# A change to a kernel

A Trainium2 kernel in Tile for eight cores. Each change is traced through the code before it is run; then its result is given, and at the end why.

## The inputs

From the reference program:

~~~python
kernel_name = 'mk_conv_seq_d2_conv_nchw64_1021e3'
~~~

The reference program's inputs, by name, type and shape, before any split over the cores:

~~~text
x: bfloat16 [16, 64, 64, 64]
L0_conv_conv_w1: bfloat16 [64, 64, 3, 3]
L0_conv_conv_b1: bfloat16 [64]
L0_conv_conv_w2: bfloat16 [64, 64, 3, 3]
L0_conv_conv_b2: bfloat16 [64]
L0_conv_in_proj_w: bfloat16 [64, 256]
L0_conv_conv1d_w: bfloat16 [128, 1, 4]
L0_conv_conv1d_b: bfloat16 [128]
L0_conv_x_proj_w: bfloat16 [128, 36]
L0_conv_dt_proj_w: bfloat16 [4, 128]
L0_conv_dt_proj_b: bfloat16 [128]
L0_conv_A_log: bfloat16 [128, 16]
L0_conv_D: bfloat16 [128]
L0_conv_out_proj_w: bfloat16 [128, 64]
L1_conv_w_cam: bfloat16 [64, 64]
L1_conv_w_q: bfloat16 [32, 64]
L1_conv_w_k: bfloat16 [32, 64]
L1_conv_w_v: bfloat16 [64, 64]
L1_conv_w_bn: bfloat16 [64, 128]
~~~

## The kernel

This version passes the check below.

~~~python
import concourse.bass as bass
import concourse.tile as tile
from concourse import mybir
from concourse.masks import make_identity
F32 = mybir.dt.float32
BF = mybir.dt.bfloat16
AF = mybir.ActivationFunctionType
ALU = mybir.AluOpType
AX = mybir.AxisListType
T = 1024
NCH = 4
NS = 16
def input_shard_spec():
    return {"x": (("core_a", "core_b", "hbm"), None, None, None)}
def kernel(tc, ins, outs):
    nc = tc.nc
    out = outs[0]
    with tc.sbuf_pool(name="sb", bufs=1) as sb, tc.psum_pool(name="ps", bufs=1) as ps:
        K(tc, nc, ins, out, sb, ps).run()
class Im:
    pass
class K:
    def __init__(self, tc, nc, ins, out, sb, ps):
        self.tc, self.nc, self.ins, self.out, self.sb, self.ps = tc, nc, ins, out, sb, ps
        self.pw = {k[8:]: v for k, v in ins.items() if k.startswith("L0_conv_")}
        self.aw = {k[8:]: v for k, v in ins.items() if k.startswith("L1_conv_")}
        self.n = 0
    def t(self, shape, dt, tag, bufs=1):
        self.n += 1
        return self.sb.tile(shape, dt, name=f"{tag}_{self.n}", tag=tag, bufs=bufs)
    def big(self):
        self.n += 1
        return self.ps.tile([128, 1024], F32, name=f"big_{self.n}", tag="big", bufs=2)
    def yb(self):
        self.n += 1
        return self.ps.tile([128, 1024], F32, name=f"y_{self.n}", tag="y", bufs=1)
    def mm(self, shape=(128, 512), dt=F32):
        self.n += 1
        return self.ps.tile(list(shape), dt, name=f"m_{self.n}", tag="m", bufs=2)
    av = mm
    def act(self, *a, **k):
        return self.tc.keep_in_program_order(self.nc.scalar.activation(*a, **k))
    def later(self, d, f):
        self.misc.setdefault(self.hs + d, []).append(f)
    def run_misc(self):
        urgent, self.urgent = self.urgent, []
        for f in urgent + self.misc.pop(self.hs, []):
            f()
    def run(self):
        self.misc, self.hs = {}, 0
        self.queue, self.urgent = [], []
        self.t_dve = self.t_act = 0.0
        self.weights()
        self.conv_alloc()
        self.conv1(0)
        self.conv1(1)
        self.conv2(0)
        self.rest_weights()
        im = [self.setup_image(0), None]
        self.pre(im[0], [0])
        self.conv1(2)
        self.conv2(1)
        steps = [(i, c, k) for i in range(2) for c in range(NCH) for k in range(NS // 2)]
        N = len(steps)
        def image1():
            im[1] = self.setup_image(1)
        at = lambda st, f: self.misc.setdefault(2 * st, []).append(f)
        at(1, lambda: self.conv1(3))
        at(2, lambda: self.conv2(2))
        at(3, lambda: self.conv2(3))
        at(4, lambda: self.pre(im[0], [1, 2, 3]))
        at(7, lambda: (image1(), self.pre(im[1], [0, 1])))
        at(9, lambda: self.pre(im[1], [2, 3]))
        self.S = {}
        for s in range(-3, N + 2):
            if s + 3 < N:
                i, c, k = steps[s + 3]
                self.loads(s + 3, im[i], c, k)
            if 0 <= s + 2 < N:
                self.da(s + 2)
            if 0 <= s + 1 < N:
                self.dbu(s + 1)
            for m in range(2):
                if s >= 0:
                    self.hs = 2 * s + m
                    self.run_misc()
                    if s < N:
                        self.scan1(s, m)
                    self.fill(2.6, 1.04)
            if 0 <= s < N:
                self.hc(s)
            if 2 <= s <= N + 1:
                self.sums(s - 2)
                i, c, k = steps[s - 2]
                if k == NS // 2 - 1:
                    self.later(1, lambda i=i, c=c: self.post(im[i], c))
        while self.misc or self.queue or self.urgent:
            self.hs += 1
            self.run_misc()
            for _ in range(3):
                if self.queue:
                    self.queue.pop(0)()
        self.send(im[0])
        self.send(im[1])
    def fill(self, dve, act):
        self.t_dve += dve
        self.t_act += act
        while self.queue and self.t_act + 0.9 <= self.t_dve:
            self.queue.pop(0)()
            self.t_act += 0.9
        if not self.queue:
            self.t_act = max(self.t_act, self.t_dve)
    def weights(self):
        nc, t, pw, aw = self.nc, self.t, self.pw, self.aw
        self.xin = t([128, 64, 64], BF, "vT", 2)
        xf = self.ins["x"].rearrange("b c h w -> (b c) h w")
        for r in range(4):
            nc.sync.dma_start(out=self.xin[:, 16 * r:16 * r + 16, :], in_=xf[:, 16 * r:16 * r + 16, :])
        idf = t([128, 128], F32, "idf")
        make_identity(nc, idf[:])
        idb = t([128, 128], BF, "idb")
        nc.vector.tensor_copy(idb[:], idf[:])
        self.idf, self.idb = idf, idb
        self.cw, self.cb, self.cbs = [], [], []
        for k in (1, 2):
            wb = t([128, 128, 9], BF, "h", 4)
            nc.gpsimd.memset(wb[:], 0.0)
            for im in range(2):
                nc.scalar.dma_start(
                    out=wb[64 * im:64 * im + 64, 64 * im:64 * im + 64, :].rearrange("p a b -> p (a b)"),
                    in_=pw[f"conv_w{k}"].rearrange("o i a b -> o (i a b)"))
            wt = t([128, 9, 128], BF, f"cwt{k}")
            for h in range(2):
                n0, n1 = (0, 4) if h == 0 else (4, 9)
                p = self.ps.tile([128, 8, 128], BF, name=f"cwp{k}{h}", tag="m", bufs=2)
                n1 = min(n1, n0 + 8)
                for j in range(n0, n1):
                    nc.tensor.transpose(p[:, j - n0, :], wb[:, :, j], idb[:])
                nc.vector.tensor_copy(wt[:, n0:n1, :], p[:, 0:n1 - n0, :])
            b0 = t([128, 1], BF, f"cb{k}b")
            for im in range(2):
                nc.scalar.dma_start(out=b0[64 * im:64 * im + 64, :], in_=pw[f"conv_b{k}"][:].unsqueeze(1))
            b1 = t([128, 1], F32, f"cb{k}f")
            nc.vector.tensor_copy(b1[:], b0[:])
            b2 = t([128, 1], F32, f"cb{k}s")
            nc.vector.tensor_scalar(b2[:], b1[:], 0.01, None, ALU.mult)
            self.cbs.append(b2)
            self.cw.append(wt)
            self.cb.append(b1)
    def rest_weights(self):
        nc, t, pw, aw = self.nc, self.t, self.pw, self.aw
        idf, idb = self.idf, self.idb
        win = t([128, 256], BF, "win")
        for im in range(2):
            nc.sync.dma_start(out=win[64 * im:64 * im + 64, :], in_=pw["in_proj_w"][:, :])
        self.win = win
        c1 = t([128, 128, 4], BF, "c1")
        nc.sync.dma_start(out=c1[:].rearrange("p d j -> p (d j)"),
                            in_=pw["conv1d_w"].rearrange("d a j -> (d a j)").unsqueeze(0).broadcast_to([128, 512]))
        wj = t([128, 4, 128], BF, "wj")
        for j in range(4):
            nc.vector.tensor_tensor(wj[:, j, :], win[:, 0:128], c1[:, :, j], ALU.mult)
        self.wj = wj
        def vec(name, key):
            b0 = t([128, 1], BF, name + "b")
            nc.sync.dma_start(out=b0[:], in_=pw[key][:].unsqueeze(1))
            b1 = t([128, 1], F32, name + "f")
            nc.vector.tensor_copy(b1[:], b0[:])
            return b1
        self.c1b = vec("c1bias", "conv1d_b")
        self.dtb = vec("dtbias", "dt_proj_b")
        Dv = vec("Dv", "D")
        self.diagD = t([128, 128], BF, "diagD")
        nc.vector.tensor_scalar(self.diagD[:], idf[:], Dv[:], None, ALU.mult)
        xp = t([128, 36], BF, "xp")
        nc.sync.dma_start(out=xp[:], in_=pw["x_proj_w"][:, :])
        self.xp = xp
        dtw = t([4, 128], BF, "dtw")
        nc.sync.dma_start(out=dtw[:], in_=pw["dt_proj_w"][:, :])
        p = self.mm((4, 128), BF)
        nc.tensor.transpose(p[:], xp[:, 0:4], idb[:])
        xpT = t([4, 128], BF, "xpT")
        nc.vector.tensor_copy(xpT[:], p[:])
        p = self.mm((128, 128))
        nc.tensor.matmul(p[:], xpT[:], dtw[:], start=True, stop=True)
        self.wdt = t([128, 128], BF, "wdt")
        nc.vector.tensor_copy(self.wdt[:], p[:])
        al = t([128, NS], BF, "al")
        alv = pw["A_log"].rearrange("(g d) n -> n d g", d=8)
        for n in range(NS):
            nc.sync.dma_start(out=al[8 * n:8 * n + 8, :], in_=alv[n])
        i8 = t([128, 8], F32, "i8")
        nc.vector.tensor_reduce(i8[:], idf[:].rearrange("p (n d) -> p d n", d=8), axis=AX.X, op=ALU.add)
        self.sel = t([128, 4, 32], BF, "sel")
        nc.vector.memset(self.sel[:], 0.0)
        for r in range(4):
            nc.vector.tensor_copy(self.sel[:, r, 8 * r:8 * r + 8], i8[:])
        alf = t([128, NS], F32, "alf")
        nc.vector.tensor_scalar(alf[:], al[:], 85.0, None, ALU.min)
        ae = t([128, NS], F32, "ae")
        self.act(ae[:], alf[:], AF.Exp)
        self.A = t([128, NS], F32, "A")
        nc.vector.tensor_scalar(self.A[:], ae[:], -1.0, None, ALU.mult)
        self.wo = t([128, 2, 64], BF, "wo")
        for im in range(2):
            nc.sync.dma_start(out=self.wo[:, im, :], in_=pw["out_proj_w"][:, :])
        wq = t([32, 64], BF, "wq")
        nc.sync.dma_start(out=wq[:], in_=aw["w_q"][:, :])
        wk = t([32, 64], BF, "wk")
        nc.sync.dma_start(out=wk[:], in_=aw["w_k"][:, :])
        p = self.mm((64, 64))
        nc.tensor.matmul(p[:], wq[:], wk[:], start=True, stop=True)
        self.gT = t([64, 2, 64], BF, "gT")
        nc.vector.tensor_copy(self.gT[:, 0, :], p[:])
        nc.vector.tensor_copy(self.gT[:, 1, :], p[:])
        ga = t([64, 64], F32, "gabs")
        g1 = t([64, 1], F32, "g1")
        self.act(ga[:], p[:], AF.Abs, accum_out=g1[:])
        p = self.mm((64, 64))
        nc.tensor.transpose(p[:], ga[:], idf[0:64, 0:64])
        g2 = t([64, 1], F32, "g2")
        nc.vector.tensor_reduce(g2[:], p[:], axis=AX.X, op=ALU.add)
        g3 = t([64, 1], F32, "g3")
        nc.vector.tensor_scalar(g3[:], g1[:], g2[:], 0.5, ALU.add, ALU.mult)
        self.gb = t([64, 128], F32, "gb")
        nc.vector.tensor_copy(self.gb[:], g3[:].to_broadcast([64, 128]))
        wc = t([64, 64], BF, "wc")
        nc.sync.dma_start(out=wc[:], in_=aw["w_cam"][:, :])
        self.wvc = t([64, 128], BF, "wvc")
        p = self.mm((64, 64), BF)
        nc.tensor.transpose(p[:], wc[:], idb[0:64, 0:64])
        nc.vector.tensor_copy(self.wvc[:, 64:128], p[:])
        wbn = t([64, 128], BF, "wbn")
        nc.sync.dma_start(out=wbn[:], in_=aw["w_bn"][:, :])
        p = self.mm((128, 64), BF)
        nc.tensor.transpose(p[:], wbn[:], idb[0:64, 0:64])
        self.wbnT = t([128, 64], BF, "wbnT")
        nc.vector.tensor_copy(self.wbnT[:], p[:])
        wv = t([128, 64], BF, "wv")
        nc.sync.dma_start(out=wv[64:128, :], in_=aw["w_v"][:, :])
        p = self.mm((64, 64))
        nc.tensor.matmul(p[:], wv[64:128, :], self.wbnT[64:128, :], start=True, stop=True)
        nc.vector.tensor_copy(self.wvc[:, 0:64], p[:])
    def conv_alloc(self):
        self.y1 = self.t([128, 64, 64], BF, "vT", 2)
        self.y2 = self.t([128, 64, 64], BF, "xk", 2)
    def conv1(self, blk):
        self.conv(self.xin, self.y1, 0, blk)
    def conv2(self, blk):
        self.conv(self.y1, self.y2, 1, blk)
    def conv(self, src, dst, k, blk):
        nc, t = self.nc, self.t
        taps = [(1, 1)] + [(a, b) for a in range(3) for b in range(3) if (a, b) != (1, 1)]
        p = self.big()
        for half in range(2):
            r0 = blk * 16 + half * 8
            po = p[:, 512 * half:512 * half + 512].rearrange("p (r w) -> p r w", w=64)
            for q, (dy, dx) in enumerate(taps):
                lo = max(r0, 1 - dy)
                hi = min(r0 + 8, 65 - dy)
                wl, wh = max(0, 1 - dx), min(64, 65 - dx)
                nc.tensor.matmul(
                    po[:, lo - r0:hi - r0, wl:wh], self.cw[k][:, dy * 3 + dx, :],
                    src[:, lo + dy - 1:hi + dy - 1, wl + dx - 1:wh + dx - 1],
                    start=(q == 0), stop=(q == 8))
        lo_ = t([128, T], F32, "da", 6)
        self.act(lo_[:], p[:], AF.Identity, bias=self.cbs[k][:], scale=0.01)
        nc.vector.scalar_tensor_tensor(dst[:, blk * 16:blk * 16 + 16, :].rearrange("p r w -> p (r w)"), p[:],
                                       self.cb[k][:], lo_[:], ALU.add, ALU.max)
    def setup_image(self, i):
        t = self.t
        im = Im()
        im.i = i
        im.u, im.zs, im.dr, im.acc = {}, {}, {}, {}
        im.xk = None
        im.carry = t([128, NS], BF, "carry", 2)
        im.xm = im.res = None
        return im
    def pre(self, im, chunks):
        nc, t = self.nc, self.t
        i = im.i
        y = self.y2[64 * i:64 * i + 64].rearrange("p r w -> p (r w)")
        pt = slice(64 * i, 64 * i + 64)
        H = (slice(0, 512), slice(512, 1024))
        us = {}
        drs = {}
        def store(name, c, src, rows):
            d = nc.dram_tensor(f"{name}_{i}_{c}", [rows, T], BF)
            nc.sync.dma_start(out=d[:, :], in_=src[:])
            im.dr[c][name] = d
        for c in chunks:
            im.dr[c] = {}
            us[c] = t([128, T], BF, "u", 3)
            p = self.big()
            for q in range(2):
                s0 = c * T + 512 * q
                for n, j in enumerate((3, 2, 1, 0)):
                    sh = 3 - j
                    lo = max(s0, sh)
                    nc.tensor.matmul(p[:, 512 * q + lo - s0:512 * q + 512], self.wj[pt, j, :],
                                     y[:, lo - sh:s0 + 512 - sh], start=(n == 0), stop=(n == 3))
            self.act(us[c][:], p[:], AF.Silu, bias=self.c1b[:])
        for c in chunks:
            z = t([128, T], BF, "zs", 2)
            p = self.big()
            for q in range(2):
                s0 = c * T + 512 * q
                nc.tensor.matmul(p[:, H[q]], self.win[pt, 128:256], y[:, s0:s0 + 512], start=True, stop=True)
            self.act(z[:], p[:], AF.Silu)
            store("zs", c, z, 128)
        for n, c in enumerate(chunks):
            u = us[c]
            store("u", c, u, 128)
            de = t([128, T], BF, "de", 2)
            p = self.big()
            for q in range(2):
                nc.tensor.matmul(p[:, H[q]], self.wdt[:], u[:, H[q]], start=True, stop=True)
            self.act(de[:], p[:], AF.Softplus, bias=self.dtb[:])
            store("de", c, de, 128)
            bcs = t([32, T], BF, "bcs", 2)
            p = self.big()
            for q in range(2):
                nc.tensor.matmul(p[0:32, H[q]], self.xp[:, 4:36], u[:, H[q]], start=True, stop=True)
            self.act(bcs[:], p[0:32, :], AF.Copy)
            store("bc", c, bcs, 32)
            def rest(c=c, u=u, de=de):
                du = t([128, T], BF, "du", 2)
                eng = nc.vector if c == 0 and i == 0 else nc.gpsimd
                eng.tensor_tensor(du[:], de[:], u[:], ALU.mult)
                store("du", c, du, 128)
            if i == 0 and c == 0:
                rest()
            else:
                rest()
        self.t_act += 3.9 * len(chunks) + 3.9
    def loads(self, s, im, c, k):
        nc, t = self.nc, self.t
        o = Im()
        self.S[s] = o
        o.im, o.c, o.k = im, c, k
        dr = im.dr[c]
        de, du, bc = dr["de"], dr["du"], dr["bc"]
        if k == 0:
            im.br = t([128, T], BF, "br", 2)
            im.cr = t([128, T], BF, "cr", 2)
            nc.sync.dma_start(out=im.br[:], in_=bc[0:16, :].unsqueeze(1).broadcast_to([16, 8, T]))
            nc.sync.dma_start(out=im.cr[:], in_=bc[16:32, :].unsqueeze(1).broadcast_to([16, 8, T]))
        if k == 2:
            im.u[c] = t([128, T], BF, "ul", 2)
            nc.sync.dma_start(out=im.u[c][:], in_=dr["u"][:, :])
            im.zs[c] = t([128, T], BF, "zl", 2)
            nc.sync.dma_start(out=im.zs[c][:], in_=dr["zs"][:, :])
        o.br, o.cr = im.br, im.cr
        dev = de[:, :].rearrange("(j r d) t -> r d j t", r=4, d=8)
        duv = du[:, :].rearrange("(j r d) t -> r d j t", r=4, d=8)
        r, jj = k // 2, k % 2
        o.dl = t([128, 2, T], BF, "dl", 3)
        o.db = t([128, 2, T], BF, "db", 4)
        for tile_, view in ((o.dl, dev), (o.db, duv)):
            for m in range(2):
                nc.sync.dma_start(out=tile_[:, m, :],
                                  in_=view[r][:, 2 * jj + m, :].unsqueeze(0).broadcast_to([16, 8, T]))
    def dbu(self, s):
        o = self.S[s]
        eng = self.nc.gpsimd if s % 4 == 3 else self.nc.vector
        eng.tensor_tensor(o.db[:], o.db[:], o.br[:].unsqueeze(1).to_broadcast([128, 2, T]), ALU.mult)
    def da(self, s):
        o = self.S[s]
        o.da = []
        for m in range(2):
            g = 4 * (2 * (o.k % 2) + m) + o.k // 2
            d = self.t([128, T], F32, "da", 6)
            self.act(d[:], o.dl[:, m, :], AF.Exp, scale=self.A[:, g:g + 1])
            o.da.append(d)
    def scan1(self, s, m):
        nc = self.nc
        o = self.S[s]
        if m == 0:
            o.h = self.t([128, 2, T], BF, "h", 4)
        n = 2 * o.k + m
        init = 0.0 if o.c == 0 else o.im.carry[:, n:n + 1]
        nc.vector.tensor_tensor_scan(o.h[:, m, :], o.da[m][:], o.db[:, m, :], init, ALU.mult, ALU.add)
    def hc(self, s):
        nc = self.nc
        o = self.S[s]
        if o.c < NCH - 1:
            nc.gpsimd.tensor_copy(o.im.carry[:, 2 * o.k:2 * o.k + 2].unsqueeze(2), o.h[:, :, T - 1:T])
        nc.gpsimd.tensor_tensor(o.h[:], o.h[:], o.cr[:].unsqueeze(1).to_broadcast([128, 2, T]), ALU.mult)
    def sums(self, s):
        nc = self.nc
        o = self.S.pop(s)
        im, c = o.im, o.c
        r, jj = o.k // 2, o.k % 2
        if o.k == 0:
            im.py = self.yb()
            for q in range(2):
                nc.tensor.matmul(im.py[:, 512 * q:512 * q + 512], self.diagD[:], im.u[c][:, 512 * q:512 * q + 512],
                                 start=True, stop=False)
        for q in range(2):
            for m in range(2):
                j = 2 * jj + m
                nc.tensor.matmul(im.py[32 * j:32 * j + 32, 512 * q:512 * q + 512], self.sel[:, r, :],
                                 o.h[:, m, 512 * q:512 * q + 512], start=False, stop=(r == 3),
                                 tile_position=(0, 32 * j))
    def post(self, im, c):
        nc, t = self.nc, self.t
        sl = slice(T * c, T * c + T)
        H = (slice(0, 512), slice(512, 1024))
        yg = t([128, T], BF, "yg", 1)
        nc.vector.tensor_tensor(yg[:], im.py[:], im.zs[c][:], ALU.mult)
        x1 = t([128, T], BF, "x1", 1)
        for q in range(2):
            p = self.mm()
            nc.tensor.matmul(p[:], self.wo[:].rearrange("p a b -> p (a b)"), yg[:, H[q]], start=True, stop=True)
            self.evac(im, x1[:, H[q]], p[:])
        def stage1():
            xm = t([64, 1], F32, "xm", 4)
            nc.vector.tensor_reduce(xm[:], x1[0:64, :], axis=AX.X, op=ALU.max, apply_absolute_value=True)
            if im.xm is not None:
                xn = t([64, 1], F32, "xm", 4)
                nc.vector.tensor_tensor(xn[:], xm[:], im.xm[:], ALU.max)
                xm = xn
            im.xm = xm
            x2 = t([64, 1], F32, "x2", 2)
            nc.vector.tensor_tensor(x2[:], xm[:], xm[:], ALU.mult)
            im.pb = self.mm((128, 1))
            nc.tensor.matmul(im.pb[:], self.gb[:], x2[:], start=True, stop=True)
        if im.xk is None:
            im.xk = t([128, 4096], BF, "xk", 2)
            im.qp = t([128, 4096], BF, "qp", 2)
            im.vT = t([128, 32, 192], BF, "vT", 2)
            nc.gpsimd.memset(im.vT[:, :, 64:128], 1.0)
        def stage2():
            s = t([128, 1], F32, "s", 2)
            nc.vector.tensor_scalar(s[:], im.pb[:], 30.0, None, ALU.is_le)
            im.s = s
            nc.vector.tensor_scalar(im.xk[:, sl], x1[:], s[:], None, ALU.mult)
            for q in range(2):
                p = self.mm()
                nc.tensor.matmul(p[:], self.gT[:].rearrange("p a b -> p (a b)"), x1[0:64, H[q]],
                                 start=True, stop=True)
                dst = im.qp[:, T * c + 512 * q:T * c + 512 * q + 512]
                if im.i == 0:
                    self.act(dst, p[:], AF.Copy, scale=s[:])
                    self.t_act += 0.5
                else:
                    nc.vector.tensor_scalar(dst, p[:], s[:], None, ALU.mult)
        def stage3():
            for h in range(2):
                p = self.mm()
                m0 = 8 * c + 4 * h
                for q in range(4):
                    m = m0 + q
                    nc.tensor.matmul(p[:, 128 * q:128 * q + 128], im.xk[0:64, 128 * m:128 * m + 128], self.wvc[:],
                                     start=True, stop=True)
                dst = im.vT[:, m0:m0 + 4, :].rearrange("p a (b e) -> p a b e", b=3)[:, :, 0:3:2, :]
                self.evac(im, dst, p[:].rearrange("p (a b e) -> p a b e", a=4, b=2))
            if c == NCH - 1:
                self.later(1, lambda: self.channel(im))
                im.ready = self.hs + 6
            self.queue += self.attn_units(im, c)
        self.later(1, stage1)
        self.later(2, stage2)
        self.later(3, stage3)
    def evac(self, im, dst, src):
        if im.i == 0:
            self.act(dst, src, AF.Copy)
            self.t_act += 0.5
        else:
            self.nc.vector.tensor_copy(dst, src)
    def attn_units(self, im, c):
        nc, t = self.nc, self.t
        last = c == NCH - 1
        units = []
        for qb in range(2 * c + 2):
            m0, m1 = (0, 8 * c + 8) if qb >= 2 * c else (8 * c, 8 * c + 8)
            units += [(qb, m, m == m0, m == m1 - 2) for m in range(m0, m1, 2)]
        pes = {}
        cur = [None]
        def energy(j):
            qb, m, _, _ = units[j]
            pes[j] = self.big()
            for g in range(2):
                nc.tensor.matmul(pes[j][:, 512 * g:512 * g + 512],
                                 im.xk[64 * g:64 * g + 64, 128 * (m + g):128 * (m + g) + 128],
                                 im.qp[64 * g:64 * g + 64, 512 * qb:512 * qb + 512], start=True, stop=True)
        def unit(j):
            qb, m, first, end = units[j]
            if j == 0:
                energy(0)
                energy(1)
            pt = t([128, 1024], BF, "P", 3)
            self.act(pt[:], pes.pop(j)[:], AF.Exp)
            if j + 2 < len(units):
                energy(j + 2)
            if first:
                cur[0] = self.av()
            po = cur[0]
            for g in range(2):
                nc.tensor.matmul(po[:], im.vT[:, m + g, 0:128], pt[:, 512 * g:512 * g + 512],
                                 start=(first and g == 0), stop=(end and g == 1))
            if end:
                def evac():
                    a = t([128, 512], F32, "acc", 9)
                    if qb not in im.acc:
                        nc.vector.tensor_copy(a[:], po[:])
                    else:
                        nc.vector.tensor_tensor(a[:], po[:], im.acc[qb][:], ALU.add)
                    im.acc[qb] = a
                    if last:
                        self.later(max(1, im.ready - self.hs + qb), lambda: self.final(im, qb))
                self.urgent.append(evac)
        return [lambda j=j: unit(j) for j in range(len(units))]
    def channel(self, im):
        nc, t = self.nc, self.t
        p = self.mm((64, 64))
        for m in range(32):
            nc.tensor.matmul(p[:], im.vT[:, m, 128:192], im.vT[:, m, 128:192], start=(m == 0), stop=(m == 31))
        e0 = t([64, 64], F32, "ce0", 2)
        e = t([64, 64], F32, "ce", 2)
        sm = t([64, 1], F32, "csm", 2)
        nm = t([64, 1], F32, "cnm", 2)
        def stage1():
            mx = t([64, 1], F32, "cmx", 2)
            nc.vector.tensor_copy(e0[:], p[:])
            nc.vector.tensor_reduce(mx[:], e0[:], axis=AX.X, op=ALU.max)
            nc.vector.tensor_scalar(nm[:], mx[:], -1.0, None, ALU.mult)
        def stage2():
            self.act(e[:], e0[:], AF.Exp, bias=nm[:], accum_out=sm[:])
        def stage3():
            r = t([64, 1], F32, "cr", 2)
            nc.vector.reciprocal(r[:], sm[:])
            at = t([64, 64], BF, "cat", 2)
            nc.vector.tensor_scalar(at[:], e[:], r[:], None, ALU.mult)
            p = self.mm((64, 64))
            nc.tensor.matmul(p[:], at[:], self.wbnT[0:64, :], start=True, stop=True)
            im.mc = t([64, 64], BF, "mc", 2)
            self.urgent.append(lambda: nc.vector.tensor_copy(im.mc[:], p[:]))
        self.urgent.append(stage1)
        self.later(2, stage2)
        self.later(3, stage3)
    def final(self, im, qb):
        nc, t = self.nc, self.t
        a = im.acc[qb]
        pT = self.mm((128, 4, 128))
        for j in range(4):
            nc.tensor.transpose(pT[:, j, :], a[:, 128 * j:128 * j + 128], self.idf[:])
        def stage1():
            r = t([128, 4], F32, "fr", 2)
            nc.vector.reciprocal(r[:], pT[:, :, 64])
            w = t([128, 4, 64], BF, "fw", 2)
            nc.vector.tensor_tensor(w[:], pT[:, :, 0:64], r[:].unsqueeze(2).to_broadcast([128, 4, 64]), ALU.mult)
            pf = self.mm((64, 512))
            qs = slice(512 * qb, 512 * qb + 512)
            nc.tensor.matmul(pf[:], im.mc[:], im.xk[0:64, qs], start=True, stop=False)
            nc.tensor.matmul(pf[:], self.idb[0:64, 0:64], im.xk[0:64, qs], start=False, stop=False)
            for j in range(4):
                nc.tensor.matmul(pf[:, 128 * j:128 * j + 128], w[:, j, :], self.idb[:], start=False, stop=(j == 3))
            self.urgent.append(lambda: stage2(pf))
        def stage2(pf):
            if im.res is None:
                im.mine = nc.dram_tensor(f"mine_{im.i}", [64, 4096], BF)
            im.res = t([64, 512], BF, "res", 2)
            nc.vector.tensor_copy(im.res[:], pf[:])
            nc.sync.dma_start(out=im.mine[:, 512 * qb:512 * qb + 512], in_=im.res[:])
        self.urgent.append(stage1)
    def send(self, im):
        nc = self.nc
        from concourse.kernels.custom_comms.mesh import tile_mesh_allgather_device
        ev = nc.dram_tensor(f"every_{im.i}", [8, 64, 4096], BF)
        tile_mesh_allgather_device(self.tc, ev[:, :, :], im.mine[:, :], replica_groups=[list(range(8))])
        o = self.out.rearrange("(r i) c h w -> r i c (h w)", i=2)
        nc.sync.dma_start(out=o[:, im.i], in_=ev[:, :, :])
~~~

## The check

Each version is built for the chip and then run in the instruction-level simulator with its race detector on. The run must end, and the outputs must be finite and agree with the reference within bounds. A version can fail by a data race, a semaphore race, a deadlock, NaN or inf, wrong values, a read of memory that it has not written, or a refusal by the build. The simulator fills memory that was never written with NaN and refuses most reads of bytes that still belong to an earlier tile. Tile gives a tile its slot at its first write; tiles of one tag take their slots in the order in which the code first writes them, while other ready work may be reordered; a deadlock over slots is found when the kernel is built.

## Change 1, to the kernel above

~~~diff
--- before.py
+++ after.py
@@ -40,6 +40,10 @@
     av = mm
     def act(self, *a, **k):
         return self.tc.keep_in_program_order(self.nc.scalar.activation(*a, **k))
+    def mul(self, *a, **k):
+        return self.tc.keep_in_program_order(self.nc.tensor.matmul(*a, **k))
+    def tra(self, *a, **k):
+        return self.tc.keep_in_program_order(self.nc.tensor.transpose(*a, **k))
     def later(self, d, f):
         self.misc.setdefault(self.hs + d, []).append(f)
     def run_misc(self):
@@ -135,7 +139,7 @@
                 p = self.ps.tile([128, 8, 128], BF, name=f"cwp{k}{h}", tag="m", bufs=2)
                 n1 = min(n1, n0 + 8)
                 for j in range(n0, n1):
-                    nc.tensor.transpose(p[:, j - n0, :], wb[:, :, j], idb[:])
+                    self.tra(p[:, j - n0, :], wb[:, :, j], idb[:])
                 nc.vector.tensor_copy(wt[:, n0:n1, :], p[:, 0:n1 - n0, :])
             b0 = t([128, 1], BF, f"cb{k}b")
             for im in range(2):
@@ -178,11 +182,11 @@
         dtw = t([4, 128], BF, "dtw")
         nc.sync.dma_start(out=dtw[:], in_=pw["dt_proj_w"][:, :])
         p = self.mm((4, 128), BF)
-        nc.tensor.transpose(p[:], xp[:, 0:4], idb[:])
+        self.tra(p[:], xp[:, 0:4], idb[:])
         xpT = t([4, 128], BF, "xpT")
         nc.vector.tensor_copy(xpT[:], p[:])
         p = self.mm((128, 128))
-        nc.tensor.matmul(p[:], xpT[:], dtw[:], start=True, stop=True)
+        self.mul(p[:], xpT[:], dtw[:], start=True, stop=True)
         self.wdt = t([128, 128], BF, "wdt")
         nc.vector.tensor_copy(self.wdt[:], p[:])
         al = t([128, NS], BF, "al")
@@ -209,7 +213,7 @@
         wk = t([32, 64], BF, "wk")
         nc.sync.dma_start(out=wk[:], in_=aw["w_k"][:, :])
         p = self.mm((64, 64))
-        nc.tensor.matmul(p[:], wq[:], wk[:], start=True, stop=True)
+        self.mul(p[:], wq[:], wk[:], start=True, stop=True)
         self.gT = t([64, 2, 64], BF, "gT")
         nc.vector.tensor_copy(self.gT[:, 0, :], p[:])
         nc.vector.tensor_copy(self.gT[:, 1, :], p[:])
@@ -217,7 +221,7 @@
         g1 = t([64, 1], F32, "g1")
         self.act(ga[:], p[:], AF.Abs, accum_out=g1[:])
         p = self.mm((64, 64))
-        nc.tensor.transpose(p[:], ga[:], idf[0:64, 0:64])
+        self.tra(p[:], ga[:], idf[0:64, 0:64])
         g2 = t([64, 1], F32, "g2")
         nc.vector.tensor_reduce(g2[:], p[:], axis=AX.X, op=ALU.add)
         g3 = t([64, 1], F32, "g3")
@@ -228,18 +232,18 @@
         nc.sync.dma_start(out=wc[:], in_=aw["w_cam"][:, :])
         self.wvc = t([64, 128], BF, "wvc")
         p = self.mm((64, 64), BF)
-        nc.tensor.transpose(p[:], wc[:], idb[0:64, 0:64])
+        self.tra(p[:], wc[:], idb[0:64, 0:64])
         nc.vector.tensor_copy(self.wvc[:, 64:128], p[:])
         wbn = t([64, 128], BF, "wbn")
         nc.sync.dma_start(out=wbn[:], in_=aw["w_bn"][:, :])
         p = self.mm((128, 64), BF)
-        nc.tensor.transpose(p[:], wbn[:], idb[0:64, 0:64])
+        self.tra(p[:], wbn[:], idb[0:64, 0:64])
         self.wbnT = t([128, 64], BF, "wbnT")
         nc.vector.tensor_copy(self.wbnT[:], p[:])
         wv = t([128, 64], BF, "wv")
         nc.sync.dma_start(out=wv[64:128, :], in_=aw["w_v"][:, :])
         p = self.mm((64, 64))
-        nc.tensor.matmul(p[:], wv[64:128, :], self.wbnT[64:128, :], start=True, stop=True)
+        self.mul(p[:], wv[64:128, :], self.wbnT[64:128, :], start=True, stop=True)
         nc.vector.tensor_copy(self.wvc[:, 0:64], p[:])
     def conv_alloc(self):
         self.y1 = self.t([128, 64, 64], BF, "vT", 2)
@@ -259,7 +263,7 @@
                 lo = max(r0, 1 - dy)
                 hi = min(r0 + 8, 65 - dy)
                 wl, wh = max(0, 1 - dx), min(64, 65 - dx)
-                nc.tensor.matmul(
+                self.mul(
                     po[:, lo - r0:hi - r0, wl:wh], self.cw[k][:, dy * 3 + dx, :],
                     src[:, lo + dy - 1:hi + dy - 1, wl + dx - 1:wh + dx - 1],
                     start=(q == 0), stop=(q == 8))
@@ -297,7 +301,7 @@
                 for n, j in enumerate((3, 2, 1, 0)):
                     sh = 3 - j
                     lo = max(s0, sh)
-                    nc.tensor.matmul(p[:, 512 * q + lo - s0:512 * q + 512], self.wj[pt, j, :],
+                    self.mul(p[:, 512 * q + lo - s0:512 * q + 512], self.wj[pt, j, :],
                                      y[:, lo - sh:s0 + 512 - sh], start=(n == 0), stop=(n == 3))
             self.act(us[c][:], p[:], AF.Silu, bias=self.c1b[:])
         for c in chunks:
@@ -305,7 +309,7 @@
             p = self.big()
             for q in range(2):
                 s0 = c * T + 512 * q
-                nc.tensor.matmul(p[:, H[q]], self.win[pt, 128:256], y[:, s0:s0 + 512], start=True, stop=True)
+                self.mul(p[:, H[q]], self.win[pt, 128:256], y[:, s0:s0 + 512], start=True, stop=True)
             self.act(z[:], p[:], AF.Silu)
             store("zs", c, z, 128)
         for n, c in enumerate(chunks):
@@ -314,13 +318,13 @@
             de = t([128, T], BF, "de", 2)
             p = self.big()
             for q in range(2):
-                nc.tensor.matmul(p[:, H[q]], self.wdt[:], u[:, H[q]], start=True, stop=True)
+                self.mul(p[:, H[q]], self.wdt[:], u[:, H[q]], start=True, stop=True)
             self.act(de[:], p[:], AF.Softplus, bias=self.dtb[:])
             store("de", c, de, 128)
             bcs = t([32, T], BF, "bcs", 2)
             p = self.big()
             for q in range(2):
-                nc.tensor.matmul(p[0:32, H[q]], self.xp[:, 4:36], u[:, H[q]], start=True, stop=True)
+                self.mul(p[0:32, H[q]], self.xp[:, 4:36], u[:, H[q]], start=True, stop=True)
             self.act(bcs[:], p[0:32, :], AF.Copy)
             store("bc", c, bcs, 32)
             def rest(c=c, u=u, de=de):
@@ -394,12 +398,12 @@
         if o.k == 0:
             im.py = self.yb()
             for q in range(2):
-                nc.tensor.matmul(im.py[:, 512 * q:512 * q + 512], self.diagD[:], im.u[c][:, 512 * q:512 * q + 512],
+                self.mul(im.py[:, 512 * q:512 * q + 512], self.diagD[:], im.u[c][:, 512 * q:512 * q + 512],
                                  start=True, stop=False)
         for q in range(2):
             for m in range(2):
                 j = 2 * jj + m
-                nc.tensor.matmul(im.py[32 * j:32 * j + 32, 512 * q:512 * q + 512], self.sel[:, r, :],
+                self.mul(im.py[32 * j:32 * j + 32, 512 * q:512 * q + 512], self.sel[:, r, :],
                                  o.h[:, m, 512 * q:512 * q + 512], start=False, stop=(r == 3),
                                  tile_position=(0, 32 * j))
     def post(self, im, c):
@@ -411,7 +415,7 @@
         x1 = t([128, T], BF, "x1", 1)
         for q in range(2):
             p = self.mm()
-            nc.tensor.matmul(p[:], self.wo[:].rearrange("p a b -> p (a b)"), yg[:, H[q]], start=True, stop=True)
+            self.mul(p[:], self.wo[:].rearrange("p a b -> p (a b)"), yg[:, H[q]], start=True, stop=True)
             self.evac(im, x1[:, H[q]], p[:])
         def stage1():
             xm = t([64, 1], F32, "xm", 4)
@@ -424,7 +428,7 @@
             x2 = t([64, 1], F32, "x2", 2)
             nc.vector.tensor_tensor(x2[:], xm[:], xm[:], ALU.mult)
             im.pb = self.mm((128, 1))
-            nc.tensor.matmul(im.pb[:], self.gb[:], x2[:], start=True, stop=True)
+            self.mul(im.pb[:], self.gb[:], x2[:], start=True, stop=True)
         if im.xk is None:
             im.xk = t([128, 4096], BF, "xk", 2)
             im.qp = t([128, 4096], BF, "qp", 2)
@@ -437,7 +441,7 @@
             nc.vector.tensor_scalar(im.xk[:, sl], x1[:], s[:], None, ALU.mult)
             for q in range(2):
                 p = self.mm()
-                nc.tensor.matmul(p[:], self.gT[:].rearrange("p a b -> p (a b)"), x1[0:64, H[q]],
+                self.mul(p[:], self.gT[:].rearrange("p a b -> p (a b)"), x1[0:64, H[q]],
                                  start=True, stop=True)
                 dst = im.qp[:, T * c + 512 * q:T * c + 512 * q + 512]
                 if im.i == 0:
@@ -451,7 +455,7 @@
                 m0 = 8 * c + 4 * h
                 for q in range(4):
                     m = m0 + q
-                    nc.tensor.matmul(p[:, 128 * q:128 * q + 128], im.xk[0:64, 128 * m:128 * m + 128], self.wvc[:],
+                    self.mul(p[:, 128 * q:128 * q + 128], im.xk[0:64, 128 * m:128 * m + 128], self.wvc[:],
                                      start=True, stop=True)
                 dst = im.vT[:, m0:m0 + 4, :].rearrange("p a (b e) -> p a b e", b=3)[:, :, 0:3:2, :]
                 self.evac(im, dst, p[:].rearrange("p (a b e) -> p a b e", a=4, b=2))
@@ -481,7 +485,7 @@
             qb, m, _, _ = units[j]
             pes[j] = self.big()
             for g in range(2):
-                nc.tensor.matmul(pes[j][:, 512 * g:512 * g + 512],
+                self.mul(pes[j][:, 512 * g:512 * g + 512],
                                  im.xk[64 * g:64 * g + 64, 128 * (m + g):128 * (m + g) + 128],
                                  im.qp[64 * g:64 * g + 64, 512 * qb:512 * qb + 512], start=True, stop=True)
         def unit(j):
@@ -497,7 +501,7 @@
                 cur[0] = self.av()
             po = cur[0]
             for g in range(2):
-                nc.tensor.matmul(po[:], im.vT[:, m + g, 0:128], pt[:, 512 * g:512 * g + 512],
+                self.mul(po[:], im.vT[:, m + g, 0:128], pt[:, 512 * g:512 * g + 512],
                                  start=(first and g == 0), stop=(end and g == 1))
             if end:
                 def evac():
@@ -515,7 +519,7 @@
         nc, t = self.nc, self.t
         p = self.mm((64, 64))
         for m in range(32):
-            nc.tensor.matmul(p[:], im.vT[:, m, 128:192], im.vT[:, m, 128:192], start=(m == 0), stop=(m == 31))
+            self.mul(p[:], im.vT[:, m, 128:192], im.vT[:, m, 128:192], start=(m == 0), stop=(m == 31))
         e0 = t([64, 64], F32, "ce0", 2)
         e = t([64, 64], F32, "ce", 2)
         sm = t([64, 1], F32, "csm", 2)
@@ -528,12 +532,12 @@
         def stage2():
             self.act(e[:], e0[:], AF.Exp, bias=nm[:], accum_out=sm[:])
         def stage3():
-            r = t([64, 1], F32, "cr", 2)
+            r = t([64, 1], F32, "crc", 2)
             nc.vector.reciprocal(r[:], sm[:])
             at = t([64, 64], BF, "cat", 2)
             nc.vector.tensor_scalar(at[:], e[:], r[:], None, ALU.mult)
             p = self.mm((64, 64))
-            nc.tensor.matmul(p[:], at[:], self.wbnT[0:64, :], start=True, stop=True)
+            self.mul(p[:], at[:], self.wbnT[0:64, :], start=True, stop=True)
             im.mc = t([64, 64], BF, "mc", 2)
             self.urgent.append(lambda: nc.vector.tensor_copy(im.mc[:], p[:]))
         self.urgent.append(stage1)
@@ -544,7 +548,7 @@
         a = im.acc[qb]
         pT = self.mm((128, 4, 128))
         for j in range(4):
-            nc.tensor.transpose(pT[:, j, :], a[:, 128 * j:128 * j + 128], self.idf[:])
+            self.tra(pT[:, j, :], a[:, 128 * j:128 * j + 128], self.idf[:])
         def stage1():
             r = t([128, 4], F32, "fr", 2)
             nc.vector.reciprocal(r[:], pT[:, :, 64])
@@ -552,10 +556,10 @@
             nc.vector.tensor_tensor(w[:], pT[:, :, 0:64], r[:].unsqueeze(2).to_broadcast([128, 4, 64]), ALU.mult)
             pf = self.mm((64, 512))
             qs = slice(512 * qb, 512 * qb + 512)
-            nc.tensor.matmul(pf[:], im.mc[:], im.xk[0:64, qs], start=True, stop=False)
-            nc.tensor.matmul(pf[:], self.idb[0:64, 0:64], im.xk[0:64, qs], start=False, stop=False)
+            self.mul(pf[:], im.mc[:], im.xk[0:64, qs], start=True, stop=False)
+            self.mul(pf[:], self.idb[0:64, 0:64], im.xk[0:64, qs], start=False, stop=False)
             for j in range(4):
-                nc.tensor.matmul(pf[:, 128 * j:128 * j + 128], w[:, j, :], self.idb[:], start=False, stop=(j == 3))
+                self.mul(pf[:, 128 * j:128 * j + 128], w[:, j, :], self.idb[:], start=False, stop=(j == 3))
             self.urgent.append(lambda: stage2(pf))
         def stage2(pf):
             if im.res is None:
~~~

### Trace

1. Hunks in order.
   - `mul` and `tra` are added; they wrap `nc.tensor.matmul` and `nc.tensor.transpose` in `keep_in_program_order`, as `act` does for ScalarE.
   - `weights` and `rest_weights`: transposes and matmuls into tag `m` (2 slots).
   - `conv` and `pre`: matmuls into `big` (2 slots of 2 banks).
   - `sums`: into `y` (1 slot).
   - `post`, its stages, `channel` and `final`: tag `m`. `energy`: tag `big`. The value matmuls of `unit`: tag `m`.
   - `channel.stage3`: the tag of `r` goes from `"cr"` to `"crc"`, 2 slots of [64,1] F32.
   - No operand, shape, start/stop flag or slice changes.

2. Operands and PSUM. Every call keeps its arguments, `tile_position` included. PSUM is 2×2 + 2 + 2 = 8 banks, as before. The `start=True` matmuls and their successors stay in emission order, so accumulation over `has_written` is unaffected: `diagD` opens both banks of `py`, and the `sel` matmuls follow. What the change adds is ordering, so the question is a cycle. VectorE, GpSimd and DMA work stays reorderable; ScalarE and now TensorE do not.

3. Can a TensorE write wait for a slot whose release needs a later TensorE or ScalarE instruction? Take `big`. Between units, `energy(j+1)` and `energy(j+2)` hold both slots until their `Exp`. A `pre` or `conv` emitted there would block. The last `pre` is `at(9, ...)`, hs 18. The first `post` comes after `sums(7)` at s=9 (hs 19), so at hs 20; `stage3` is at hs 23 and only it fills the queue. No overlap. Within units, `Exp(j)` is emitted before `energy(j+2)`; at a list's end `if j + 2 < len(units)` leaves nothing outstanding, so the next list's `energy(0)`, `energy(1)` find free slots.

4. Tag `m`. The accumulator `cur[0]` is written by TensorE over 4 to 16 units with other `m` tiles emitted between. It holds one slot and needs later matmuls. Can two tiles of that kind be live? The queue is one list, and an `av` ends before the next begins, so one only. All other `m` tiles get their TensorE writes in one run: `im.pb`, `pT`, `pf`, the `channel` p, the `post` p's. The second slot serves them.

5. The readers of that second slot are sometimes emitted later. `pf` at hs h is read by `stage2` at h+1, and a new `pT` at h may need its slot. That read is `nc.vector.tensor_copy(im.res[:], pf[:])`, VectorE, needing only a `res` slot (2, freed by DMA). `im.pb` is read by `tensor_scalar` in `stage2`; `pT` is read into `fw`, whose older slots are freed by matmuls already emitted. The `channel` p goes to `e0` on VectorE. For image 0, `evac` goes through ScalarE right after its matmul, behind only Exps whose energies are earlier. No reader lies behind the waiting matmul.

6. `av` end: unit j+1 may write av2 before `evac` of av1 is emitted. With `pb` and av1 holding both slots, av2 waits on VectorE: on the `tensor_scalar` that reads `pb`, or on `evac`, which needs an `acc` slot. One image holds 8 accs and each replacement frees the old, so 9 suffice. Entering image 1, final(qb) of image 0 frees slots by transposes. Chunk 3 has 6×4 + 2×16 = 56 units; finals 0 to 5 run from `ready + qb`, long before its end. Slots are available without a later transpose.

7. Data order for `final`: `pf` needs `im.mc`. With `channel` at hs c, `stage3` is at c+3 and the copy at c+4. `ready` is the post stage3's hs + 6, that is c+5, so `pf` comes at c+6 or later. Emitted earlier, so satisfied.

8. Tag `y`: `py` of chunk c is read by `yg`. `sums` for k=7 runs at hs 2s+1, `post` is at 2s+2, and the next k=0 `sums` follows that step's misc. The reader precedes the writer.

9. `h` and `da`: `scan1(s)` needs `h(s-4)`, released by `sums(s-4)` emitted in step s-2. At s=1, `da` holds steps 1, 2, 3 (6 tiles) when `conv1(3)` asks for `lo_`. That ScalarE write waits on VectorE `scan1(1,0)`. `h(1)` takes the fourth slot, after wb1, wb2, h(0); nothing later on TensorE is needed. At s=3, `lo_` of `conv2(3)` waits on scan(3,0), and `h(3)` takes wb2's slot, freed by the early transposes. At s=4, `h(4)` needs `sums(0)`, emitted at s=2 before `conv2(3)`. No cycle.

10. The old tag: why rename? With `r` in `"cr"`, both slots can hold `im.cr` of running and preloaded chunks. `r` would wait for `hc` of later steps, these for scans, these for `h` slots freed by `sums` behind the `at` matmul in the now fixed TensorE order: a cycle. The new tag `crc` takes `r` off that path; its only reader is the next line's `tensor_scalar`.

11. Space, since the pool is nearly full. Per partition: vT 24576, idf and idb 768, h 16384, cwt 4608, biases 192, other weights 6912, xk and qp 32768, da 24576, u 6144, zs/de/bcs/du 16384, br/cr/ul/zl 16384, dl 12288, db 16384, yg and x1 4096, carry/xm/x2/s 320, P 6144, acc 18432, ce0 and ce 1024, csm/cnm/cmx/cat/mc 704, fr/fw/res 3136. That is 212224. `crc` adds 2×32 = 64, giving 212288. The Trainium skill's SBUF page gives about 208 KiB usable, 212992. It fits, by a few hundred bytes.

12. Remaining tags: `xk` goes y2, image 0, image 1; y2's last readers are `pre` at hs 18. `vT` reuses xin and y1, last read by the convs at s=1 and s=3. `u`, `de`, `du`, `zs` are released by stores and multiplies emitted before the reuse.

13. Weighing: values cannot change, as only order is added. The riskiest point is `m` with an open accumulator; `self.urgent.append(evac)` puts the release on unordered VectorE, which closes it. The body of `keep_in_program_order` is not printed; ScalarE already uses it. The forecast is a pass, with a slot deadlock the main residual risk.

Verdict before the run: it passes the check (chance of passing: 79 in 100).

### Result

The version passed the check.

## Why change 1 passed

A near version deadlocked:

~~~text
concourse.bass_interp.DeadlockException: Deadlock detected!
Tile zl_739_2741 (needed by I-2742, InstDMACopy from kernel.py::356) is waiting for a slot of tag 'zl' of pool 'sb' (bufs=2); all of that tag's slots are held by zl_473_1819, zl_597_2257.
Tile br_845_3110 (needed by I-3112, InstDMACopy from kernel.py::350) is waiting for a slot of tag 'br' of pool 'sb' (bufs=2); all of that tag's slots are held by br_564_2150, br_702_2614.
Tile ul_877_3224 (needed by I-3225, InstDMACopy from kernel.py::354) is waiting for a slot of tag 'ul' of pool 'sb' (bufs=2); all of that tag's slots are held by ul_596_2255, ul_738_2739.
[cut]
~~~

From that version to this one:

~~~diff
--- before.py
+++ after.py
@@ -533,5 +533,5 @@
             self.act(e[:], e0[:], AF.Exp, bias=nm[:], accum_out=sm[:])
         def stage3():
-            r = t([64, 1], F32, "cr", 2)
+            r = t([64, 1], F32, "crc", 2)
             nc.vector.reciprocal(r[:], sm[:])
             at = t([64, 64], BF, "cat", 2)
~~~

The easiest place to break was the chunk-long reads of `im.cr` meeting the reciprocal's `r`, once TensorE order is fixed. The near version differs only in `r = t([64, 1], F32, "cr", 2)`.

Image 0's last `post` runs at hs 68, `channel` at 72 and its `stage3` at 75 (s=37, m=1). By then `loads(40)` has taken a second `cr` slot, for image 1's chunk 1. So `r` waits for chunk 0's `im.cr`, last read by `hc(39)`. That needs `h(39)`, the slot of `h(35)`, released by `sums(35)`. Those matmuls are written after the `at` matmul, and `self.mul` holds them behind it. The `at` matmul waits for `r`: a cycle. The passing kernel before the change, also with `"cr"`, left TensorE free to run `sums(35)` first.

The rule comes from the code plus Tile's slots per tag. `"crc"` gives `r` its own two slots.

The printed message shows only downstream waits, and its `cr` line is likely in the cut part. They fit: likely `zl_473_1819` is image 1's chunk 0, which `post` never reaches, and `br_564_2150` is chunk 1, whose `dbu` stops when `db` fills.

On a chip. No chip run of this version is shown, and a pass in the simulator leaves that open.

The trace in hindsight. The forecast was right, and step 10 decided it: it names the cycle through `cr`, `hc`, the scans, `h` and `sums` behind the `at` matmul, though without step numbers.

Step 13 misplaces the risk in "The riskiest point is `m` with an open accumulator": the near run broke with `r` in `"cr"`, and that one tag separates it from the pass.

Step 5 is false in "behind only Exps whose energies are earlier": ScalarE's fixed order also puts the `da` Exps ahead, and they read `dl`. The conclusion stands, since `da(s+2)` waits for `scan1(s-1, ...)`, whose `h` slot is freed by `sums(s-5)`, written in step s-3.

Recounted and right: 56 units in step 6, the hs values in steps 3 and 7, the slots in step 9, and 212224 + 64 = 212288 in step 11.

The pass settles the doubts over `m`, `acc` and `big` for this build. Step 13 rests on the unprinted body of `keep_in_program_order`, as it says.

To carry over. When a change fixes an engine's program order, look for a tag shared by a short temporary and long-lived tiles. Check whether the temporary's slot is freed only through work written later on that engine.
